# Masked cross-attention plus a top-2 routed FFN in raw Bass: pipelined attention and routing, tokens sorted by expert through DRAM rows, two expert passes

A Trainium2 kernel in raw Bass, reviewed for correctness before it was run.

## The reference

~~~python
import numpy as np
import jax
import jax.numpy as jnp
def _softmax(x, axis=-1):
    return jax.nn.softmax(x, axis=axis)
def _gelu(x):
    return jax.nn.gelu(x, approximate=True)
def _silu(x):
    return jax.nn.silu(x)
def _sigmoid(x):
    return jax.nn.sigmoid(x)
def _layernorm(x, axis=-1, eps=1e-05):
    m = jnp.mean(x, axis=axis, keepdims=True)
    v = jnp.var(x, axis=axis, keepdims=True)
    return (x - m) / jnp.sqrt(v + eps)
def _scatter_add(tgt, idx, src, axis=0):
    return tgt.at[idx].add(src)
def _segment_sum(src, seg, n):
    return jax.ops.segment_sum(src, seg, n)
kernel_name = 'mk_xattn_ffn_d1_seqx_r4_d671fd'
def setup_inputs(seed: int=0):
    np.random.seed(seed)
    _w = jnp.asarray
    def _rec_inputs():
        import jax
        import jax.numpy as jnp
        _rk = jax.random.key(seed)
        x = -0.000125 + 0.9999 * jax.random.normal(jax.random.fold_in(_rk, 1), (64, 128, 512), jnp.float32)
        _lenS = 128 - jax.random.randint(jax.random.fold_in(_rk, 7), (64,), 0, max(1, 128 // 4) + 1, jnp.int32)
        _lenS2 = 128 - jax.random.randint(jax.random.fold_in(_rk, 8), (64,), 0, max(1, 128 // 4) + 1, jnp.int32)
        _ctx_2048P = jax.random.normal(jax.random.fold_in(_rk, 11), (64, 16, 512), jnp.float32)
        _ctx_2048c = jax.random.dirichlet(jax.random.fold_in(_rk, 511), 0.3 * jnp.ones((16,), jnp.float32), (64, 128))
        _ctx_2048t = jnp.einsum('bsk,bkd->bsd', _ctx_2048c, _ctx_2048P)
        _ctx_2048t = _ctx_2048t * jax.lax.rsqrt(jnp.mean(jnp.square(_ctx_2048t)) + 1e-12) * 0.953939
        ctx_2048 = -0.000514642 + 1.00011 * (_ctx_2048t + 0.3 * jax.random.normal(jax.random.fold_in(_rk, 611), (64, 128, 512), jnp.float32))
        _validS = jnp.arange(128)[None, :] < _lenS[:, None]
        _validS2 = jnp.arange(128)[None, :] < _lenS2[:, None]
        _causal = jnp.tril(jnp.ones((128, 128), dtype=bool))
        mask_BxS2_bk0 = jnp.logical_not(jnp.broadcast_to(_validS2[:, :], (64, 128)))
        return (x, ctx_2048, mask_BxS2_bk0)
    x, ctx_2048, mask_BxS2_bk0 = _rec_inputs()
    def _L0_xattn_setup():
        import jax, jax.numpy as jnp
        import numpy as np
        key = jax.random.key(seed)
        k1, k2, k3 = jax.random.split(key, 3)
        B, S, D, M = (8, 512, 512, 128)
        hidden_states = jax.random.normal(k1, (B, S, D), dtype=jnp.float32)
        memory_tokens = jax.random.normal(k2, (B, M, D), dtype=jnp.float32)
        memory_mask = jax.random.randint(k3, (B, M), 0, 2).astype(jnp.bool_)
        return {'hidden_states': hidden_states, 'memory_tokens': memory_tokens, 'memory_mask': memory_mask}
    _L0_xattn_all = _L0_xattn_setup()
    _L0_xattn_in = {k: v for k, v in _L0_xattn_all.items() if k in ()}
    del _L0_xattn_all
    def _L0_ffn_setup():
        import jax, jax.numpy as jnp
        import numpy as np
        B, S, H = (4, 512, 512)
        E = 8
        F = H // E
        TOPK = 2
        LORA_R = 16
        LORA_SCALE = 1.0
        key = jax.random.key(seed)
        ks = jax.random.split(key, 7)
        x = jax.random.normal(ks[0], (B, S, H), dtype=jnp.float32)
        G = jax.random.normal(ks[1], (H, E), dtype=jnp.float32)
        gate_w = jax.random.normal(ks[2], (E, F, H), dtype=jnp.float32) * np.float32(np.sqrt(2.0 / H))
        up_w = jax.random.normal(ks[3], (E, F, H), dtype=jnp.float32) * np.float32(np.sqrt(2.0 / H))
        down_w = jax.random.normal(ks[4], (E, H, F), dtype=jnp.float32) * np.float32(np.sqrt(2.0 / F))
        lora_A = jax.random.normal(ks[5], (E, LORA_R, H), dtype=jnp.float32) * np.float32(np.sqrt(2.0 / H))
        lora_B = jax.random.normal(ks[6], (E, H, LORA_R), dtype=jnp.float32) * np.float32(np.sqrt(2.0 / LORA_R))
        return {'x': x, 'G': G, 'gate_w': gate_w, 'up_w': up_w, 'down_w': down_w, 'lora_A': lora_A, 'lora_B': lora_B}
    _L0_ffn_all = _L0_ffn_setup()
    _L0_ffn_in = {k: v for k, v in _L0_ffn_all.items() if k in ('G', 'gate_w', 'up_w', 'down_w', 'lora_A', 'lora_B')}
    del _L0_ffn_all
    return {'x': x, 'ctx_2048': ctx_2048, 'mask_BxS2_bk0': mask_BxS2_bk0, 'L0_ffn_G': _L0_ffn_in['G'], 'L0_ffn_gate_w': _L0_ffn_in['gate_w'], 'L0_ffn_up_w': _L0_ffn_in['up_w'], 'L0_ffn_down_w': _L0_ffn_in['down_w'], 'L0_ffn_lora_A': _L0_ffn_in['lora_A'], 'L0_ffn_lora_B': _L0_ffn_in['lora_B']}
def reference(x, ctx_2048, mask_BxS2_bk0, L0_ffn_G, L0_ffn_gate_w, L0_ffn_up_w, L0_ffn_down_w, L0_ffn_lora_A, L0_ffn_lora_B):
    import jax
    import jax.numpy as jnp
    def _L0_xattn_ref(hidden_states, memory_tokens, memory_mask):
        import jax, jax.numpy as jnp
        import numpy as np
        B, S, D = hidden_states.shape
        scale = 1.0 / jnp.sqrt(jnp.asarray(D, hidden_states.dtype))
        scores = jnp.einsum('bsd,bmd->bsm', hidden_states, memory_tokens) * scale
        neg_inf = jnp.asarray(-1e+30, scores.dtype)
        scores = jnp.where(memory_mask[:, None, :], scores, neg_inf)
        attn = jax.nn.softmax(scores, axis=-1)
        readout = jnp.einsum('bsm,bmd->bsd', attn, memory_tokens)
        valid_b = jnp.any(memory_mask, axis=-1)
        out = jnp.where(valid_b[:, None, None], readout, jnp.zeros_like(readout))
        return out
    def _L0_ffn_ref(x, G, gate_w, up_w, down_w, lora_A, lora_B):
        import jax, jax.numpy as jnp
        import numpy as np
        B, S, H = (4, 512, 512)
        E = 8
        F = H // E
        TOPK = 2
        LORA_R = 16
        LORA_SCALE = 1.0
        scores = jax.nn.softmax(jnp.einsum('bsh,he->bse', x, G), axis=-1)
        value, indices = jax.lax.top_k(scores, TOPK)
        onehot = jax.nn.one_hot(indices, E, dtype=value.dtype)
        w = jnp.einsum('bsk,bske->bse', value, onehot)
        gate = jax.nn.silu(jnp.einsum('bsh,efh->bsef', x, gate_w))
        up = jnp.einsum('bsh,efh->bsef', x, up_w)
        gated = gate * up
        out = jnp.einsum('bsef,bse,ehf->bsh', gated, w, down_w)
        lr = jnp.einsum('bsh,erh->bser', x, lora_A)
        out = out + LORA_SCALE * jnp.einsum('bser,bse,ehr->bsh', lr, w, lora_B)
        return out
    x = x + _L0_xattn_ref(_layernorm(x, axis=-1), ctx_2048, mask_BxS2_bk0)
    x = x + _L0_ffn_ref(_layernorm(x, axis=-1), L0_ffn_G, L0_ffn_gate_w, L0_ffn_up_w, L0_ffn_down_w, L0_ffn_lora_A, L0_ffn_lora_B)
    return x
_drawn_inputs = setup_inputs
def setup_inputs(seed=0):
    import zlib
    import numpy as np
    out = dict(_drawn_inputs(seed))
    spreads = {}
    factors = {}
    for name, (base, spread) in spreads.items():
        noise = np.random.default_rng([zlib.crc32(name.encode()), seed]).standard_normal(out[name].shape)
        drawn = base * np.exp(spread * noise) if base else spread * noise
        out[name] = jnp.asarray(drawn.astype(out[name].dtype))
    for name, factor in factors.items():
        out[name] = (out[name] * factor).astype(out[name].dtype)
    return out
~~~

## The kernel

A first version; none has passed the check yet.

The kernel runs layernorm, masked cross-attention and the residual add one 128-token tile at a time, software-pipelined over the five engines, and routes the tokens in groups of four tiles. Each finished row, with its statistics, gate weights, row numbers and token id, is scattered into a DRAM array where pairs of experts grow towards each other from the ends of a shared region. A small table then tells every 128-row block its expert and first row. Two passes of 71 blocks apply the first and the second chosen expert, the second pass scattering straight to the output, so each token pays for two experts and not eight.

~~~python
from contextlib import ExitStack
import numpy as np
import concourse.bass as bass
from concourse import mybir
F32 = mybir.dt.float32
BF16 = mybir.dt.bfloat16
I32 = mybir.dt.int32
U32 = mybir.dt.uint32
U8 = mybir.dt.uint8
ALU = mybir.AluOpType
ACT = mybir.ActivationFunctionType
AX = mybir.AxisListType
B, S, D = 64, 128, 512
P = 128
KD = D // P
E, FE, R = 8, 64, 16
TOK = B * S
EPS = 1e-5
BIG = 1e30
SCALE = 1.0 / np.sqrt(float(D))
TB = 4
NB = B // TB
REGION = TOK + 2 * P
NOWHERE = E // 2 * REGION
ROWS = NOWHERE + P
SKIP = 1 << 20
XW, MEAN, RSTD, W1, ROW1, W2, ROW2, TOKEN = 520, 512, 513, 514, 515, 516, 517, 518
ZW, H_AT, META = 1028, D, 2 * D
NMETA = 3
NQ = TOK // P + E - 1
GU = 2 * FE + R
KG = FE + R
WE = KD * GU + D
RX, RC, RE = 9, 4, 16
RI, RO = 4, 6
IDENT, BEFORE, BASE, SIGN, BLOCK0, STEP, IOTA, UPTO, PART, IDS = 0, 128, 256, 264, 272, 280, 288, 296, 360, 361
NCONST = IDS + TB
def xattn_moe(nc, x, cc, mask, wd, g, consts, out):
    with ExitStack() as stack:
        def sb(name, shape, dt=F32):
            return stack.enter_context(nc.sbuf_tensor(name, [P] + shape, dt))
        def sem(name):
            return stack.enter_context(nc.semaphore(name))
        def bank(name):
            return stack.enter_context(nc.psum_tensor(name, [P, 512], F32))
        banks = [bank(f"bank{i}") for i in range(8)]
        xT_ps, sc_ps, pT_ps, h2T_ps = banks[0], banks[1], banks[2], banks[5]
        rd_ps, rt_ps = banks[3:5], banks[6:8]
        hT_ps, gu_ps, gT_ps, y_ps = banks[0:2], banks[2:4], banks[4], banks[5:7]
        wd_sb = sb("wd_sb", [E, WE])
        wd_flat = wd_sb[:].rearrange("p e f -> p (e f)")
        g_sb = sb("g_sb", [KD, E])
        const_sb = sb("const_sb", [NCONST])
        ident = const_sb[:, IDENT:IDENT + P]
        before, ones = sb("before", [P], BF16), sb("ones", [P], BF16)
        nhalf, nhalf4 = sb("nhalf", [1]), sb("nhalf4", [TB])
        pad = sb("pad", [ZW])
        x_sb = sb("x_sb", [RX, D])
        cc_sb = sb("cc_sb", [RC, 2, D])
        mask_sb = sb("mask_sb", [B, S], U8)
        bias, valid, offset = sb("bias", [TB, S]), sb("valid", [B]), sb("offset", [TB])
        st1, mv1, var1, rstd1 = sb("st1", [2, 6]), sb("mv1", [2, TB, 2]), sb("var1", [TB]), sb("rstd1", [2, TB])
        xn, xnT = sb("xn", [2, D]), sb("xnT", [2, KD, P])
        masked, rowmin = sb("masked", [2, S]), sb("rowmin", [2, 1])
        prob, rowsum, rinv = sb("prob", [2, S]), sb("rowsum", [2, 1]), sb("rinv", [2, 1])
        pT = sb("pT", [2, S])
        xe = sb("xe", [RE, XW])
        st2, var2 = sb("st2", [2, 6]), sb("var2", [2, 1])
        h2, h2T = sb("h2", [2, D]), sb("h2T", [2, KD, P])
        top, which = sb("top", [TB, E]), sb("which", [TB, E], U32)
        lexp, lsum, linv = sb("lexp", [TB, E]), sb("lsum", [TB]), sb("linv", [TB])
        hot = sb("hot", [2, TB + 1, 2 * E], BF16)
        place = sb("place", [TB, 2, E])
        counts, blocks = sb("counts", [2, E], I32), sb("blocks", [2, E], I32)
        ends2, ends, past = sb("ends2", [2, E, E]), sb("ends", [2, E]), sb("past", [2, E])
        begins, first_row = sb("begins", [2, E]), sb("first_row", [2, E + 1])
        jump, jumps = sb("jump", [2, E]), sb("jumps", [2])
        expert, table = sb("expert", [2]), sb("table", [4])
        table_i, fill_i = sb("table_i", [4, P], I32), sb("fill_i", [2 * E], I32)
        bi, bo = sb("bi", [RI, ZW]), sb("bo", [RO, ZW])
        hT = sb("hT", [2, KD, P])
        th, t1, gg, ggT = sb("th", [2, FE]), sb("t1", [2, KG]), sb("gg", [2, KG]), sb("ggT", [2, P])
        x1_rows = nc.dram_tensor("x1_rows", (ROWS, XW), F32).ap()
        z_rows = nc.dram_tensor("z_rows", (ROWS, ZW), F32).ap()
        out_rows = out.rearrange("b s d -> (b s) d")
        x_loaded = [sem(f"x_loaded{i}") for i in range(RX)]
        cc_loaded = [sem(f"cc_loaded{i}") for i in range(RC)]
        const_loaded, g_loaded, mask_loaded, wd_loaded = map(sem, ("const_loaded", "g_loaded", "mask_loaded", "wd_loaded"))
        set_up, pad_set, before_ready = sem("set_up"), sem("pad_set"), sem("before_ready")
        st1_done, mv1_ready, rstd1_step, xn_ready = map(sem, ("st1_done", "mv1_ready", "rstd1_step", "xn_ready"))
        xT_done, xnT_ready, scores_done = map(sem, ("xT_done", "xnT_ready", "scores_done"))
        valid_ready, offset_ready, bias_ready = sem("valid_ready"), sem("offset_ready"), sem("bias_ready")
        masked_ready, prob_ready, rinv_ready = map(sem, ("masked_ready", "prob_ready", "rinv_ready"))
        pT_done, pT_ready, readout_done, x1_ready = map(sem, ("pT_done", "pT_ready", "readout_done", "x1_ready"))
        st2_done, mv2_ready, rstd2_step, h2_ready = map(sem, ("st2_done", "mv2_ready", "rstd2_step", "h2_ready"))
        h2T_done, h2T_ready, logits_done = map(sem, ("h2T_done", "h2T_ready", "logits_done"))
        top_ready, which_ready, gap_ready, lexp_ready, hot_ready = map(sem, ("top_ready", "which_ready", "gap_ready", "lexp_ready", "hot_ready"))
        lsum_ready, linv_ready, count_done, place_step, row_ready, seen_ready = map(
            sem, ("lsum_ready", "linv_ready", "count_done", "place_step", "row_ready", "seen_ready"))
        x1_scattered = [sem(f"x1_scattered{i}") for i in range(RE // TB)]
        total_done, tab_step, table_ready, tabT_done, tabT_ready, fill_ready = map(
            sem, ("total_done", "tab_step", "table_ready", "tabT_done", "tabT_ready", "fill_ready"))
        padded1, padded2 = sem("padded1"), sem("padded2")
        block_loaded = [sem(f"block_loaded{i}") for i in range(RI)]
        block_stored = [sem(f"block_stored{i}") for i in range(RO)]
        h_ready, hT_done, hT_ready, gu_done, th_ready, t1_ready, gg_ready, ggT_done, ggT_ready, y_done, meta_ready, z_ready = map(
            sem, ("h_ready", "hT_done", "hT_ready", "gu_done", "th_ready", "t1_ready", "gg_ready", "ggT_done", "ggT_ready",
                  "y_done", "meta_ready", "z_ready"))
        def stored_before(q, s):
            return 16 * len(range(s, q, RO))
        block = stack.enter_context(nc.Block())
        @block.sync
        def _(sp):
            def load_x(n):
                if n >= RX:
                    sp.wait_ge(x1_ready, n - RX + 1)
                sp.dma_start(x_sb[:, n % RX, :], x[n]).then_inc(x_loaded[n % RX], 16)
            def load_cc(n):
                if n >= RC:
                    sp.wait_ge(readout_done, n - RC + 1)
                sp.dma_start(cc_sb[:, n % RC, :, :], cc[n]).then_inc(cc_loaded[n % RC], 16)
            load_x(0)
            load_x(1)
            load_x(2)
            load_x(3)
            sp.dma_start(const_sb[:], consts).then_inc(const_loaded, 16)
            load_cc(0)
            for m in range(4):
                n = B // 4
                sp.dma_start(mask_sb[:, m * n:(m + 1) * n, :], mask[m * n:(m + 1) * n].partition_broadcast(P)).then_inc(mask_loaded, 16)
                if m == 0:
                    load_x(4)
                    load_cc(1)
                    sp.dma_start(g_sb[:], g).then_inc(g_loaded, 16)
            load_x(5)
            load_cc(2)
            load_x(6)
            load_cc(3)
            load_x(7)
            load_x(8)
            for n in range(4, B):
                load_cc(n)
                if n + 5 < B:
                    load_x(n + 5)
                if n % 2 == 0 and n // 2 - 2 < E:
                    e = n // 2 - 2
                    sp.dma_start(wd_sb[:, e, :], wd[:, e, :]).then_inc(wd_loaded, 16)
            def fill(rows, width, k, filled):
                for e in range(E):
                    at = sp.value_load(fill_i[0:1, k * E + e:k * E + e + 1], min_val=0, max_val=NOWHERE - P)
                    sp.dma_start(rows[bass.ds(at, P), :], pad[:, 0:width]).then_inc(filled, 16)
                sp.dma_start(rows[NOWHERE:NOWHERE + P, :], pad[:, 0:width]).then_inc(filled, 16)
            def load_block(q, rows, width):
                k, at = divmod(q, NQ)
                first = sp.value_load(table_i[0:1, 2 + k, at:at + 1], min_val=0, max_val=NOWHERE)
                if q >= RI:
                    sp.wait_ge(z_ready, q - RI + 1)
                sp.dma_start(bi[:, q % RI, 0:width], rows[bass.ds(first, P), :]).then_inc(block_loaded[q % RI], 16)
            sp.wait_ge(pad_set, 2)
            sp.wait_ge(fill_ready, 1)
            fill(x1_rows, XW, 0, padded1)
            sp.wait_ge(tabT_ready, 1)
            for i in range(RE // TB):
                sp.wait_ge(x1_scattered[i], 16 * RE * (B // RE) // (RE // TB))
            sp.wait_ge(padded1, 16 * (E + 1))
            for q in range(NQ):
                load_block(q, x1_rows, XW)
                if q == 3:
                    fill(z_rows, ZW, 1, padded2)
            sp.wait_ge(padded2, 16 * (E + 1))
            for s in range(RO):
                sp.wait_ge(block_stored[s], stored_before(NQ, s))
            for q in range(NQ, 2 * NQ):
                load_block(q, z_rows, ZW)
            for s in range(RO):
                sp.wait_ge(block_stored[s], stored_before(2 * NQ, s))
        @block.tensor
        def _(pe):
            def turn_x(n):
                pe.wait_ge(xn_ready, n + 1)
                if n >= 1:
                    pe.wait_ge(xnT_ready, n)
                for k in range(KD):
                    mm = pe.transpose(xT_ps[:, k * P:(k + 1) * P], xn[:, n % 2, k * P:(k + 1) * P], ident)
                mm.then_inc(xT_done, 1)
            def scores(n):
                pe.wait_ge(xnT_ready, n + 1)
                pe.wait_ge(cc_loaded[n % RC], 16 * (n // RC + 1))
                if n >= 1:
                    pe.wait_ge(masked_ready, n)
                for k in range(KD):
                    mm = pe.matmul(sc_ps[:, 0:S], xnT[:, n % 2, k, :], cc_sb[:, n % RC, 1, k * S:(k + 1) * S], start=(k == 0), stop=(k == KD - 1))
                mm.then_inc(scores_done, 1)
            def turn_prob(n):
                pe.wait_ge(prob_ready, n + 1)
                if n >= 1:
                    pe.wait_ge(pT_ready, n)
                pe.transpose(pT_ps[:, 0:S], prob[:, n % 2, :], ident).then_inc(pT_done, 1)
            def readout(n):
                pe.wait_ge(pT_ready, n + 1)
                if n >= 2:
                    pe.wait_ge(x1_ready, n - 1)
                pe.matmul(rd_ps[n % 2][:], pT[:, n % 2, :], cc_sb[:, n % RC, 0, :], start=True, stop=True).then_inc(readout_done, 1)
            def turn_h2(n):
                pe.wait_ge(h2_ready, n + 1)
                if n >= 1:
                    pe.wait_ge(h2T_ready, n)
                for k in range(KD):
                    mm = pe.transpose(h2T_ps[:, k * P:(k + 1) * P], h2[:, n % 2, k * P:(k + 1) * P], ident)
                mm.then_inc(h2T_done, 1)
            def logits(n):
                m, b = divmod(n, TB)
                pe.wait_ge(h2T_ready, n + 1)
                if n == 0:
                    pe.wait_ge(g_loaded, 16)
                if b == 0 and m >= 2:
                    pe.wait_ge(place_step, 3 * (m - 2) + 1)
                for k in range(KD):
                    mm = pe.matmul(rt_ps[m % 2][:, b * E:(b + 1) * E], h2T[:, n % 2, k, :], g_sb[:, k, :], start=(k == 0), stop=(k == KD - 1))
                mm.then_inc(logits_done, 1)
            def rank(m):
                i, width = m % 2, 2 * E
                counted = rt_ps[i][:, 64:64 + TB * width]
                pe.wait_ge(hot_ready, m + 1)
                pe.wait_ge(seen_ready, m + 1)
                if m == 0:
                    pe.wait_ge(before_ready, 1)
                chosen = hot[:, i, 0:TB, :].rearrange("p b f -> p (b f)")
                pe.matmul(counted, before[:], chosen, start=True, stop=False)
                for back in range(1, TB):
                    pe.matmul(counted[:, back * width:], ones[:], chosen[:, 0:(TB - back) * width], start=False, stop=False)
                pe.matmul(counted, ones[:], hot[:, i, TB:TB + 1, :].broadcast_to([P, TB, width]), start=False, stop=True).then_inc(count_done, 1)
            pe.wait_ge(const_loaded, 16)
            for t in range(B + 8):
                if t < B:
                    turn_x(t)
                if 0 <= t - 4 < B:
                    logits(t - 4)
                if t >= 9 and (t - 9) % TB == 0 and (t - 9) // TB < NB:
                    rank((t - 9) // TB)
                if 0 <= t - 1 < B:
                    turn_prob(t - 1)
                if t < B:
                    scores(t)
                if 0 <= t - 3 < B:
                    turn_h2(t - 3)
                if 0 <= t - 1 < B:
                    readout(t - 1)
            rank(NB - 1)
            pe.wait_ge(seen_ready, NB + 1)
            pe.matmul(rt_ps[NB % 2][:, 0:2 * E], ones[:], hot[:, NB % 2, TB, :], start=True, stop=True).then_inc(total_done, 1)
            pe.wait_ge(table_ready, 1)
            for k in range(4):
                mm = pe.matmul(rt_ps[1][0:1, k * P:(k + 1) * P], table[:, k:k + 1], ident, start=True, stop=True)
            mm.then_inc(tabT_done, 1)
            def turn_h(q):
                if q < NQ:
                    pe.wait_ge(h_ready, q + 1)
                    h = bo[:, q % RO, H_AT:H_AT + D]
                else:
                    pe.wait_ge(block_loaded[q % RI], 16 * (q // RI + 1))
                    h = bi[:, q % RI, H_AT:H_AT + D]
                if q >= 2:
                    pe.wait_ge(hT_ready, q - 1)
                for k in range(KD):
                    mm = pe.transpose(hT_ps[q % 2][:, k * P:(k + 1) * P], h[:, k * P:(k + 1) * P], ident)
                mm.then_inc(hT_done, 1)
            def expert_at(q):
                k, at = divmod(q, NQ)
                return pe.value_load(table_i[0:1, k, at:at + 1], min_val=0, max_val=(E - 1) * WE)
            def gate_up(q, at):
                pe.wait_ge(hT_ready, q + 1)
                if q >= 2:
                    pe.wait_ge(gg_ready, q - 1)
                for k in range(KD):
                    mm = pe.matmul(gu_ps[q % 2][:, 0:GU], hT[:, q % 2, k, :], wd_flat[:, bass.ds(at + k * GU, GU)], start=(k == 0), stop=(k == KD - 1))
                mm.then_inc(gu_done, 1)
            def turn_gated(q):
                pe.wait_ge(gg_ready, q + 1)
                if q >= 1:
                    pe.wait_ge(ggT_ready, q)
                pe.transpose(gT_ps[0:KG, 0:P], gg[:, q % 2, :], ident).then_inc(ggT_done, 1)
            def down(q, at):
                pe.wait_ge(ggT_ready, q + 1)
                if q >= 2:
                    pe.wait_ge(z_ready, q - 1)
                pe.matmul(y_ps[q % 2][:], ggT[0:KG, q % 2, :], wd_flat[0:KG, bass.ds(at + KD * GU, D)], start=True, stop=True).then_inc(y_done, 1)
            pe.wait_ge(tabT_ready, 1)
            pe.wait_ge(wd_loaded, 16 * E)
            experts = {}
            for t in range(2 * NQ + 2):
                if t < 2 * NQ:
                    experts[t] = expert_at(t)
                if 0 <= t - 2:
                    turn_gated(t - 2)
                if t < 2 * NQ:
                    turn_h(t)
                if 0 <= t - 1 < 2 * NQ:
                    gate_up(t - 1, experts[t - 1])
                if 0 <= t - 2:
                    down(t - 2, experts.pop(t - 2))
        @block.scalar
        def _(act):
            def keep_xT(n):
                act.wait_ge(xT_done, n + 1)
                if n >= 2:
                    act.wait_ge(scores_done, n - 1)
                act.copy(xnT[:, n % 2, :, :], xT_ps[:].rearrange("p (k s) -> p k s", k=KD)).then_inc(xnT_ready, 1)
            def keep_pT(n):
                act.wait_ge(pT_done, n + 1)
                if n >= 2:
                    act.wait_ge(readout_done, n - 1)
                act.activation(pT[:, n % 2, :], pT_ps[:, 0:S], ACT.Copy, scale=valid[:, n:n + 1]).then_inc(pT_ready, 1)
            def keep_h2T(n):
                act.wait_ge(h2T_done, n + 1)
                if n >= 2:
                    act.wait_ge(logits_done, n - 1)
                act.copy(h2T[:, n % 2, :, :], h2T_ps[:].rearrange("p (k s) -> p k s", k=KD)).then_inc(h2T_ready, 1)
            def mask_bias(m):
                act.wait_ge(offset_ready, m + 1)
                if m >= 1:
                    act.wait_ge(masked_ready, TB * m)
                for b in range(TB):
                    copy = act.activation(bias[:, b, :], mask_sb[:, TB * m + b, :], ACT.Identity, scale=BIG, bias=offset[:, b:b + 1])
                copy.then_inc(bias_ready, 1)
            def softmax_exp(n):
                act.wait_ge(masked_ready, n + 1)
                if n >= 2:
                    act.wait_ge(pT_done, n - 1)
                    act.wait_ge(rinv_ready, n - 1)
                act.activation(prob[:, n % 2, :], masked[:, n % 2, :], ACT.Exp, scale=-1.0, bias=rowmin[:, n % 2, :],
                               accum_out=rowsum[:, n % 2, :]).then_inc(prob_ready, 1)
            def router_exp(m):
                act.wait_ge(gap_ready, m + 1)
                act.activation(lexp[:], top[:], ACT.Exp).then_inc(lexp_ready, 1)
            act.wait_ge(const_loaded, 16)
            act.copy(before[:], const_sb[:, BEFORE:BEFORE + P]).then_inc(before_ready, 1)
            for t in range(B + 8):
                if t < B and t % TB == 0:
                    mask_bias(t // TB)
                if t < B:
                    keep_xT(t)
                if 0 <= t - 1 < B:
                    keep_pT(t - 1)
                if 0 <= t - 3 < B:
                    keep_h2T(t - 3)
                if t < B:
                    softmax_exp(t)
                if t >= 8 and (t - 8) % TB == 0 and (t - 8) // TB < NB:
                    router_exp((t - 8) // TB)
            router_exp(NB - 1)
            act.wait_ge(tabT_done, 1)
            act.copy(table_i[0:1, :, :], rt_ps[1][0:1, :].rearrange("p (k q) -> p k q", k=4)).then_inc(tabT_ready, 1)
            def keep_hT(q):
                act.wait_ge(hT_done, q + 1)
                if q >= 2:
                    act.wait_ge(gu_done, q - 1)
                act.copy(hT[:, q % 2, :, :], hT_ps[q % 2][:].rearrange("p (k s) -> p k s", k=KD)).then_inc(hT_ready, 1)
            def half_tanh(q):
                act.wait_ge(gu_done, q + 1)
                if q >= 2:
                    act.wait_ge(t1_ready, q - 1)
                act.activation(th[:, q % 2, :], gu_ps[q % 2][:, 0:FE], ACT.Tanh, scale=0.5).then_inc(th_ready, 1)
            def keep_gated(q):
                act.wait_ge(ggT_done, q + 1)
                if q >= 2:
                    act.wait_ge(y_done, q - 1)
                act.copy(ggT[0:KG, q % 2, :], gT_ps[0:KG, 0:P]).then_inc(ggT_ready, 1)
            for t in range(2 * NQ + 2):
                if 0 <= t - 2:
                    keep_gated(t - 2)
                if t < 2 * NQ:
                    keep_hT(t)
                if 0 <= t - 1 < 2 * NQ:
                    half_tanh(t - 1)
        @block.vector
        def _(dve):
            def stats_x(n):
                m, b = divmod(n, TB)
                dve.wait_ge(x_loaded[n % RX], 16 * (n // RX + 1))
                if n >= 2:
                    dve.wait_ge(mv1_ready, n - 1)
                dve.bn_stats(st1[:, n % 2, :], x_sb[:, n % RX, :]).then_inc(st1_done, 1)
                if m >= 2:
                    dve.wait_ge(xn_ready, n - 2 * TB + 1)
                dve.wait_ge(st1_done, n + 1)
                dve.bn_aggr(mv1[:, m % 2, b, :], st1[:, n % 2, :]).then_inc(mv1_ready, 1)
            def any_valid(m):
                tiles = slice(TB * m, TB * m + TB)
                if m % (NB // 4) == 0:
                    dve.wait_ge(mask_loaded, 16 * (m // (NB // 4) + 1))
                dve.tensor_reduce(valid[:, tiles], mask_sb[:, tiles, :], AX.X, ALU.max).then_inc(valid_ready, 1)
                dve.wait_ge(valid_ready, m + 1)
                if m >= 1:
                    dve.wait_ge(bias_ready, m)
                dve.tensor_scalar(offset[:], valid[:, tiles], -BIG, None, ALU.mult).then_inc(offset_ready, 1)
            def normalise_x(n):
                m, b = divmod(n, TB)
                dve.wait_ge(rstd1_step, 2 * m + 2)
                if n >= 2:
                    dve.wait_ge(xT_done, n - 1)
                dve.tensor_scalar(xn[:, n % 2, :], x_sb[:, n % RX, :], mv1[:, m % 2, b, 0:1], rstd1[:, m % 2, b:b + 1],
                                  ALU.subtract, ALU.mult).then_inc(xn_ready, 1)
            def mask_scores(n):
                dve.wait_ge(scores_done, n + 1)
                dve.wait_ge(bias_ready, n // TB + 1)
                if n >= 2:
                    dve.wait_ge(prob_ready, n - 1)
                dve.tensor_tensor_reduce(masked[:, n % 2, :], sc_ps[:, 0:S], bias[:, n % TB, :], -SCALE, 3e38, ALU.add, ALU.min,
                                         rowmin[:, n % 2, :]).then_inc(masked_ready, 1)
            def row_weights(n):
                dve.wait_ge(prob_ready, n + 1)
                if n >= 2:
                    dve.wait_ge(x1_ready, n - 1)
                dve.reciprocal(rinv[:, n % 2, :], rowsum[:, n % 2, :]).then_inc(rinv_ready, 1)
            def add_readout(n):
                m, b = divmod(n, TB)
                dve.wait_ge(rinv_ready, n + 1)
                dve.wait_ge(readout_done, n + 1)
                if n >= RE and b == 0:
                    slots = RE // TB
                    dve.wait_ge(x1_scattered[m % slots], 16 * TB * (m // slots))
                dve.scalar_tensor_tensor(out=xe[:, n % RE, 0:D], in0=rd_ps[n % 2][:], scalar=rinv[:, n % 2, :], in1=x_sb[:, n % RX, :],
                                         op0=ALU.mult, op1=ALU.add).then_inc(x1_ready, 1)
            def stats_x1(n):
                dve.wait_ge(x1_ready, n + 1)
                if n >= 2:
                    dve.wait_ge(mv2_ready, n - 1)
                dve.bn_stats(st2[:, n % 2, :], xe[:, n % RE, 0:D]).then_inc(st2_done, 1)
                dve.wait_ge(st2_done, n + 1)
                dve.bn_aggr(xe[:, n % RE, MEAN:RSTD + 1], st2[:, n % 2, :]).then_inc(mv2_ready, 1)
            def normalise_x1(n):
                dve.wait_ge(rstd2_step, 2 * n + 2)
                if n >= 2:
                    dve.wait_ge(h2T_done, n - 1)
                dve.tensor_scalar(h2[:, n % 2, :], xe[:, n % RE, 0:D], xe[:, n % RE, MEAN:MEAN + 1], xe[:, n % RE, RSTD:RSTD + 1],
                                  ALU.subtract, ALU.mult).then_inc(h2_ready, 1)
            def slots_of(m):
                at = TB * m % RE
                return slice(at, at + TB)
            def pick(m):
                ps = rt_ps[m % 2]
                dve.wait_ge(logits_done, TB * m + TB)
                if m >= 1:
                    dve.wait_ge(lexp_ready, m)
                for b in range(TB):
                    op = dve.max(top[:, b, :], ps[:, b * E:(b + 1) * E])
                op.then_inc(top_ready, 1)
                dve.wait_ge(top_ready, m + 1)
                if m >= 1:
                    dve.wait_ge(hot_ready, m)
                for b in range(TB):
                    op = dve.max_index(which[:, b, :], top[:, b, :], ps[:, b * E:(b + 1) * E])
                op.then_inc(which_ready, 1)
            def choose(m):
                dve.wait_ge(which_ready, m + 1)
                dve.tensor_tensor(hot[:, m % 2, 0:TB, :].rearrange("p b (k e) -> p b k e", k=2),
                                  which[:, :, 0:2].rearrange("p b (k o) -> p b k o", o=1).broadcast_to([P, TB, 2, E]),
                                  const_sb[:, IOTA:IOTA + E].rearrange("p (b k e) -> p b k e", b=1, k=1).broadcast_to([P, TB, 2, E]),
                                  ALU.is_equal).then_inc(hot_ready, 1)
                dve.tensor_tensor(top[:], top[:], top[:, :, 0:1].broadcast_to([P, TB, E]), ALU.subtract).then_inc(gap_ready, 1)
            def seen(m):
                dve.wait_ge(hot_ready, m + 1)
                with nc.allow_low_precision(reason="counts of at most B tokens are exact in bf16"):
                    dve.tensor_reduce(hot[:, 1 - m % 2, TB, :], hot[:, m % 2, :, :].rearrange("p b f -> p f b"), AX.X, ALU.add).then_inc(seen_ready, 1)
            def weigh(m):
                dve.wait_ge(lexp_ready, m + 1)
                dve.tensor_reduce(lsum[:], lexp[:], AX.X, ALU.add).then_inc(lsum_ready, 1)
                dve.wait_ge(lsum_ready, m + 1)
                dve.reciprocal(linv[:], lsum[:]).then_inc(linv_ready, 1)
                dve.wait_ge(linv_ready, m + 1)
                dve.scalar_tensor_tensor(out=xe[:, slots_of(m), W1:W2 + 1:2], in0=lexp[:, :, 0:2], scalar=0.5,
                                         in1=linv[:].rearrange("p (b o) -> p b o", o=1).broadcast_to([P, TB, 2]),
                                         op0=ALU.mult, op1=ALU.mult)
            def locate(m):
                ps = rt_ps[m % 2][:, 64:64 + 2 * E * TB].rearrange("p (b k e) -> p (b k) e", b=TB, k=2)
                base = const_sb[:, BASE:BASE + E].rearrange("p (b e) -> p b e", b=1).broadcast_to([P, 2 * TB, E])
                sign = const_sb[:, SIGN:SIGN + E].rearrange("p (b e) -> p b e", b=1).broadcast_to([P, 2 * TB, E])
                spots = place[:].rearrange("p b k e -> p (b k) e")
                dve.wait_ge(count_done, m + 1)
                if m >= 1:
                    dve.wait_ge(row_ready, m)
                dve.tensor_tensor(spots, ps, sign, ALU.mult).then_inc(place_step, 1)
                dve.wait_ge(place_step, 3 * m + 1)
                dve.tensor_tensor(spots, spots, base, ALU.add).then_inc(place_step, 1)
                dve.wait_ge(place_step, 3 * m + 2)
                dve.tensor_tensor(place[:], place[:], hot[:, m % 2, 0:TB, :].rearrange("p b (k e) -> p b k e", k=2), ALU.mult).then_inc(place_step, 1)
                dve.tensor_scalar(xe[:, slots_of(m), TOKEN].bitcast(I32), const_sb[:, IDS:IDS + TB], float(TB * P * m), None, ALU.add)
                dve.wait_ge(place_step, 3 * m + 3)
                with nc.allow_low_precision(reason="one row number and zeros, exact in float32"):
                    dve.tensor_reduce(xe[:, slots_of(m), ROW1:ROW2 + 1:2].bitcast(I32), place[:], AX.X, ALU.add).then_inc(row_ready, 1)
            dve.memset(hot[:, 0, TB, :], 0.0).then_inc(seen_ready, 1)
            for n in range(4):
                stats_x(n)
            dve.wait_ge(const_loaded, 16)
            any_valid(0)
            normalise_x(0)
            for t in range(B + 8):
                if t + 4 < B:
                    stats_x(t + 4)
                if t + 1 < B:
                    normalise_x(t + 1)
                if 0 <= t - 2 < B:
                    normalise_x1(t - 2)
                m, part = divmod(t - 8, TB)
                if m >= 0:
                    if part == 0:
                        pick(m)
                        choose(m)
                        seen(m)
                    if part == 1:
                        weigh(m)
                        locate(m)
                if t % TB == 2 and t // TB + 1 < NB:
                    any_valid(t // TB + 1)
                if t < B:
                    mask_scores(t)
                if 0 <= t - 1 < B:
                    row_weights(t - 1)
                    add_readout(t - 1)
                    stats_x1(t - 1)
            pick(NB - 1)
            choose(NB - 1)
            seen(NB - 1)
            weigh(NB - 1)
            locate(NB - 1)
            def of_expert(at):
                return const_sb[:, at:at + E].rearrange("p (k e) -> p k e", k=1).broadcast_to([P, 2, E])
            total = rt_ps[NB % 2][:, 0:2 * E].rearrange("p (k e) -> p k e", k=2)
            upto = const_sb[:, UPTO:UPTO + E * E].rearrange("p (k e f) -> p k e f", k=1, e=E).broadcast_to([P, 2, E, E])
            q_here = const_sb[:, PART:PART + 1]
            dve.memset(first_row[:, :, E], float(NOWHERE))
            dve.wait_ge(total_done, 1)
            dve.tensor_scalar(counts[:], total, float(P - 1), None, ALU.add).then_inc(tab_step, 1)
            dve.tensor_tensor(begins[:], total, of_expert(SIGN), ALU.mult).then_inc(tab_step, 1)
            dve.wait_ge(tab_step, 1)
            dve.tensor_scalar(blocks[:], counts[:], 7, None, ALU.logical_shift_right).then_inc(tab_step, 1)
            dve.wait_ge(tab_step, 2)
            dve.tensor_tensor(fill_i[:].rearrange("p (k e) -> p k e", k=2), begins[:], of_expert(BLOCK0), ALU.add).then_inc(fill_ready, 1)
            dve.wait_ge(tab_step, 3)
            dve.tensor_tensor(ends2[:], blocks[:].rearrange("p k (o e) -> p k o e", o=1).broadcast_to([P, 2, E, E]), upto, ALU.mult).then_inc(tab_step, 1)
            dve.wait_ge(tab_step, 4)
            dve.tensor_reduce(ends[:], ends2[:], AX.X, ALU.add).then_inc(tab_step, 1)
            dve.wait_ge(tab_step, 5)
            dve.wait_ge(fill_ready, 1)
            dve.tensor_tensor(begins[:], ends[:], blocks[:], ALU.subtract).then_inc(tab_step, 1)
            dve.tensor_scalar(past[:], ends[:], q_here, None, ALU.is_le).then_inc(tab_step, 1)
            dve.wait_ge(tab_step, 6)
            dve.scalar_tensor_tensor(out=begins[:], in0=begins[:], scalar=q_here, in1=of_expert(STEP), op0=ALU.subtract, op1=ALU.mult).then_inc(tab_step, 1)
            dve.wait_ge(tab_step, 7)
            dve.tensor_reduce(expert[:], past[:], AX.X, ALU.add).then_inc(tab_step, 1)
            dve.wait_ge(tab_step, 8)
            dve.tensor_tensor(first_row[:, :, 0:E], begins[:], of_expert(BLOCK0), ALU.add).then_inc(tab_step, 1)
            dve.wait_ge(tab_step, 9)
            dve.tensor_scalar(table[:, 0:2], expert[:], float(E - 1), float(WE), ALU.min, ALU.mult).then_inc(tab_step, 1)
            dve.wait_ge(tab_step, 10)
            dve.tensor_tensor(jump[:], first_row[:, :, 1:], first_row[:, :, 0:E], ALU.subtract).then_inc(tab_step, 1)
            dve.wait_ge(tab_step, 12)
            dve.tensor_tensor(jump[:], jump[:], past[:], ALU.mult).then_inc(tab_step, 1)
            dve.wait_ge(tab_step, 13)
            dve.tensor_reduce(jumps[:], jump[:], AX.X, ALU.add).then_inc(tab_step, 1)
            dve.wait_ge(tab_step, 14)
            dve.tensor_tensor(table[:, 2:4], jumps[:], first_row[:, :, 0], ALU.add).then_inc(table_ready, 1)
            def normalise(q):
                i, o = q % RI, q % RO
                dve.wait_ge(block_loaded[i], 16 * (q // RI + 1))
                if q >= RO:
                    dve.wait_ge(block_stored[o], stored_before(q, o))
                dve.tensor_scalar(bo[:, o, H_AT:H_AT + D], bi[:, i, 0:D], bi[:, i, MEAN:MEAN + 1], bi[:, i, RSTD:RSTD + 1],
                                  ALU.subtract, ALU.mult).then_inc(h_ready, 1)
            def gated(q):
                j = q % 2
                dve.wait_ge(th_ready, q + 1)
                if q >= 2:
                    dve.wait_ge(gg_ready, q - 1)
                dve.scalar_tensor_tensor(out=t1[:, j, 0:FE], in0=th[:, j, :], scalar=1.0, in1=gu_ps[j][:, 0:FE],
                                         op0=ALU.add, op1=ALU.mult).then_inc(t1_ready, 1)
                dve.wait_ge(t1_ready, q + 1)
                if q >= 2:
                    dve.wait_ge(ggT_done, q - 1)
                dve.tensor_tensor(gg[:, j, :], t1[:, j, :], gu_ps[j][:, FE:GU], ALU.mult).then_inc(gg_ready, 1)
            def add_expert(q):
                i, o = q % RI, q % RO
                meta, w = (W2, W1) if q < NQ else (META, META)
                if q >= NQ:
                    dve.wait_ge(block_stored[o], stored_before(q, o))
                dve.tensor_copy(bo[:, o, META:META + NMETA].bitcast(I32), bi[:, i, meta:meta + NMETA].bitcast(I32)).then_inc(meta_ready, 1)
                dve.wait_ge(y_done, q + 1)
                dve.scalar_tensor_tensor(out=bo[:, o, 0:D], in0=y_ps[q % 2][:], scalar=bi[:, i, w:w + 1], in1=bi[:, i, 0:D],
                                         op0=ALU.mult, op1=ALU.add).then_inc(z_ready, 1)
            dve.memset(t1[:, :, FE:KG], 2.0)
            normalise(0)
            for t in range(2 * NQ + 2):
                if t + 1 < NQ:
                    normalise(t + 1)
                if 0 <= t - 1 < 2 * NQ:
                    gated(t - 1)
                if 0 <= t - 2:
                    add_expert(t - 2)
        @block.gpsimd
        def _(pool):
            def rstd_x(m):
                pool.wait_ge(mv1_ready, TB * m + TB)
                if m >= 1:
                    pool.wait_ge(rstd1_step, 2 * m)
                pool.tensor_scalar(var1[:], mv1[:, m % 2, :, 1], EPS, None, ALU.add).then_inc(rstd1_step, 1)
                pool.wait_ge(rstd1_step, 2 * m + 1)
                if m >= 2:
                    pool.wait_ge(xn_ready, TB * (m - 1))
                pool.tensor_tensor(rstd1[:, m % 2, :], var1[:], nhalf4[:], ALU.pow).then_inc(rstd1_step, 1)
            def rstd_x1(n):
                at = xe[:, n % RE, RSTD:RSTD + 1]
                pool.wait_ge(mv2_ready, n + 1)
                if n >= 2:
                    pool.wait_ge(rstd2_step, 2 * (n - 1))
                pool.tensor_scalar(var2[:, n % 2, :], at, EPS, None, ALU.add).then_inc(rstd2_step, 1)
                pool.wait_ge(rstd2_step, 2 * n + 1)
                pool.tensor_tensor(at, var2[:, n % 2, :], nhalf[:], ALU.pow).then_inc(rstd2_step, 1)
            def scatter_x1(n):
                m = n // TB
                pool.wait_ge(row_ready, m + 1)
                pool.indirect_dma_start(
                    out=x1_rows[:, :], out_offset=bass.IndirectOffsetOnAxis(ap=xe[:, n % RE, ROW1:ROW1 + 1].bitcast(I32), axis=0),
                    in_=xe[:, n % RE, :], in_offset=None, bounds_check=ROWS - 1, oob_is_err=False).then_inc(x1_scattered[m % (RE // TB)], 16)
            def scatter_block(q, rows, nrows, width, at):
                o = q % RO
                pool.wait_ge(z_ready, q + 1)
                pool.wait_ge(meta_ready, q + 1)
                pool.indirect_dma_start(
                    out=rows, out_offset=bass.IndirectOffsetOnAxis(ap=bo[:, o, META + at:META + at + 1].bitcast(I32), axis=0),
                    in_=bo[:, o, 0:width], in_offset=None, bounds_check=nrows - 1, oob_is_err=False).then_inc(block_stored[o], 16)
            pool.memset(nhalf[:], -0.5)
            pool.memset(nhalf4[:], -0.5).then_inc(set_up, 1)
            pool.memset(ones[:], 1.0).then_inc(set_up, 1)
            pool.memset(pad[:], 0.0).then_inc(pad_set, 1)
            pool.wait_ge(set_up, 2)
            rstd_x(0)
            pool.wait_ge(pad_set, 1)
            pool.memset(pad[:, ROW2:ROW2 + 1].bitcast(I32), SKIP)
            pool.memset(pad[:, META + 1:META + 3].bitcast(I32), SKIP).then_inc(pad_set, 1)
            for t in range(B + 8):
                if t % TB == 3 and t // TB + 1 < NB:
                    rstd_x(t // TB + 1)
                if 0 <= t - 1 < B:
                    rstd_x1(t - 1)
                if 0 <= t - 10:
                    scatter_x1(t - 10)
            for n in range(B - 2, B):
                scatter_x1(n)
            for q in range(2 * NQ):
                if q < NQ:
                    scatter_block(q, z_rows[:, :], ROWS, ZW, 1)
                else:
                    scatter_block(q, out_rows, TOK, D, 2)
def kernel(x, ctx_2048, mask_BxS2_bk0, L0_ffn_G, L0_ffn_gate_w, L0_ffn_up_w, L0_ffn_down_w, L0_ffn_lora_A, L0_ffn_lora_B):
    import concourse.bacc as bacc
    from concourse.bass_utils import run_bass_kernel_spmd
    x, ctx = np.asarray(x), np.asarray(ctx_2048)
    mask = np.asarray(mask_BxS2_bk0)
    by_feature = ctx.transpose(0, 2, 1).reshape(B, KD, P, S).transpose(0, 2, 1, 3).reshape(B, P, D)
    cc = np.concatenate([ctx, by_feature], 2).reshape(B, P, 2, D)
    into = np.concatenate([np.asarray(w) for w in (L0_ffn_gate_w, L0_ffn_up_w, L0_ffn_lora_A)], 1)
    into = into.transpose(2, 0, 1).reshape(KD, P, E, GU).transpose(1, 2, 0, 3).reshape(P, E, KD * GU)
    back = np.concatenate([np.asarray(w).transpose(2, 0, 1) for w in (L0_ffn_down_w, L0_ffn_lora_B)], 0)
    wd = np.concatenate([into, np.concatenate([back, np.zeros((P - KG, E, D), np.float32)], 0)], 2)
    g = np.asarray(L0_ffn_G).reshape(KD, P, E).transpose(1, 0, 2)
    consts = np.zeros((P, NCONST), np.float32)
    consts[:, IDENT:IDENT + P] = np.eye(P)
    consts[:, BEFORE:BEFORE + P] = np.triu(np.ones((P, P)), 1)
    low, odd = np.arange(E) // 2 * REGION, np.arange(E) % 2
    consts[:, BASE:BASE + E] = low + odd * (REGION - 1)
    consts[:, SIGN:SIGN + E] = 1 - 2 * odd
    consts[:, BLOCK0:BLOCK0 + E] = low + odd * (REGION - P)
    consts[:, STEP:STEP + E] = P * (2 * odd - 1)
    consts[:, IOTA:IOTA + E] = np.arange(E)
    consts[:, UPTO:UPTO + E * E] = np.tril(np.ones((E, E))).reshape(-1)
    consts[:, PART] = np.arange(P)
    consts[:, IDS:IDS + TB] = np.arange(P)[:, None] + P * np.arange(TB)
    arrays = {"x": x, "cc": cc, "mask": mask, "wd": wd, "g": g, "consts": consts}
    arrays = {f"in_{n}": np.ascontiguousarray(a) for n, a in arrays.items()}
    nc = bacc.Bacc("TRN2", target_bir_lowering=False, num_devices=1)
    args = [nc.dram_tensor(n, a.shape, mybir.dt.from_np(a.dtype), kind="ExternalInput").ap() for n, a in arrays.items()]
    args.append(nc.dram_tensor("out_x", (B, S, D), F32, kind="ExternalOutput").ap())
    xattn_moe(nc, *args)
    return run_bass_kernel_spmd(nc, [arrays], core_ids=[0]).results[0]["out_x"]
~~~

## The check

The check is the build for the chip, then a run in the instruction-level simulator with its race detector on. The run must end, and the outputs must be finite and agree with the reference within bounds. The ways it can end:

A. it passes
B. a data race: two accesses to the same memory (SBUF, PSUM or DRAM) that nothing orders, a PSUM bank conflict among them
C. a semaphore race: a wait that different increments can meet, or an increment or clear that is not ordered with a wait and can change what the wait sees
D. deadlock or hang: instructions wait on each other for ever, whether the build finds the cycle, the simulator stops, or the run times out
E. NaN or inf turns up in an output or on the way
F. wrong values: finite, but they differ from the reference by more than the check allows
G. a read of memory that was never written or still holds another tile's data, or an access out of bounds
H. the build refuses the kernel: no space, an operand or instruction that the hardware rules do not allow, or a check of the builder such as low-precision accumulation
I. the chip stops the program with an error

## The review, before the run

**Routing groups at the end of the attention loops (least trust).** PE, ACT, DVE and Pool loop `for t in range(B + 8)`, so t runs from 0 to 71.
- On DVE, `divmod(t - 8, TB)` gives m = 15, part 0 at t = 68 and part 1 at t = 69. Group 15 is therefore picked, chosen, counted, weighed and located inside the loop.
- ACT meets `(t - 8) // TB < NB` at t = 68, and PE calls `rank(15)` at t = 69.
- After the loops the code again calls `rank(NB - 1)`, `router_exp(NB - 1)` and `pick/choose/seen/weigh/locate(NB - 1)`. Group 15 runs twice, with thresholds the first run has already met.

What orders the second run:
- The second `rank(15)` waits for `hot_ready` 16 and `seen_ready` 16, both already reached. It rewrites `rt_ps[1][:, 64:128]` while the loop's `locate(15)` may be reading it. PE does not wait on `place_step`. The Trainium skill's PSUM page counts a PE write and a VectorE access to one bank and quadrant at the same time as a collision.
- The second `router_exp(15)` waits for `gap_ready` 16, already reached. It writes `lexp` while the first `weigh(15)` reads it, and reads `top` while the second `pick` rewrites it.
- The second `choose` writes `hot[:, 1, 0:TB, :]` while the second `rank` reads it.
- The second `weigh` and `locate` write `xe` columns while scatters released by the first `row_ready` 16 read them.
- Same-engine waits such as `top_ready` 16 no longer cover the second `max`.

The values would repeat, but the accesses are unordered.

**Boundary between the expert passes.** At t = 71 PE issues `turn_h(71)` before `gate_up(70)`. It waits for `block_loaded[3]` at 16·18 = 288, while the first pass supplies 17 loads, 272. SP issues load 71 only after `block_stored[4]` reaches 192, which includes block 70. Block 70 needs `down(70)`, at PE t = 72. That is a cycle, so the run would hang here if it got this far. The duplicated group comes earlier in time.

**`mask_loaded`.** Four DMAs share it and are in flight together, yet `any_valid` waits for 16, 32 and 48. The skill's DMA page warns that a later transfer's increments can fill such a count. Every other partly waited stream has a semaphore per slot or group. This would be a semaphore fault, and an earlier one, if the detector does not treat DMAs of one queue as ordered.

**Unwritten columns.** `xe` column 519 and `bo` column 1027 are never written but are scattered and reloaded. No compute reads them, so NaN there reaches no result.

**Checked and found safe.**
- SBUF is about 200 KB per partition against about 208 KiB usable. There are 89 semaphores.
- `x_sb`, `cc_sb`, `xn`, `xnT`, `prob`, `pT`, `h2` and `h2T` reuse are each covered by a consumer's count.
- `xe` reuse waits for 16·TB·(m//4) on the group's scatter semaphore.
- `ones` reaches PE through `set_up`, `rstd1_step` and `xn_ready`.
- Accumulation groups in `rt_ps` are never open together.
- Block count: the sum of ceilings is at most 71 = NQ. The even and odd regions, plus 128 pad rows each, fit in 8448.
- `tab_step` increments 1 to 14 match their waits.
- Pad rows carry zero weight and SKIP.
- `blocks`, `first_row` and the telescoped `jump` select the right expert.
- (tanh(g/2)+1)·g, with 2.0 for the LoRA columns and half weights, equals the reference.
- Mask bias cancels to exactly 0 for kept positions. Rows with no kept position are zeroed by `valid`.

**Build doubts.** These are the bool mask through `from_np`, the broadcast 3-D moving operand in `rank`, and the argument order of `tensor_tensor_reduce`.

Chances: A 2%, B 45%, C 23%, D 13%, E 4%, F 1%, G 3%, H 8%, I 1%.

Forecast: B

## The result

The version failed with a semaphore race.

~~~text
SemaphoreRace: DVE (I-14798) waits for semaphore $115 mask_loaded >= 16, which can be met by SP (I-58) (incremented it to 16) and also by SP (I-64) (incremented it to 64): on hardware the wait may pass after either.
~~~

## The repair

A later version passed the same check. Against the failing version:

~~~diff
--- before.py
+++ after.py
@@ -31,6 +31,7 @@
 GU = 2 * FE + R
 KG = FE + R
 WE = KD * GU + D
+TICKS = 2 * (NQ + 2)
 RX, RC, RE = 9, 4, 16
 RI, RO = 4, 6
 IDENT, BEFORE, BASE, SIGN, BLOCK0, STEP, IOTA, UPTO, PART, IDS = 0, 128, 256, 264, 272, 280, 288, 296, 360, 361
@@ -85,7 +86,8 @@
         out_rows = out.rearrange("b s d -> (b s) d")
         x_loaded = [sem(f"x_loaded{i}") for i in range(RX)]
         cc_loaded = [sem(f"cc_loaded{i}") for i in range(RC)]
-        const_loaded, g_loaded, mask_loaded, wd_loaded = map(sem, ("const_loaded", "g_loaded", "mask_loaded", "wd_loaded"))
+        const_loaded, g_loaded, wd_loaded = map(sem, ("const_loaded", "g_loaded", "wd_loaded"))
+        mask_loaded = [sem(f"mask_loaded{i}") for i in range(4)]
         set_up, pad_set, before_ready = sem("set_up"), sem("pad_set"), sem("before_ready")
         st1_done, mv1_ready, rstd1_step, xn_ready = map(sem, ("st1_done", "mv1_ready", "rstd1_step", "xn_ready"))
         xT_done, xnT_ready, scores_done = map(sem, ("xT_done", "xnT_ready", "scores_done"))
@@ -108,6 +110,9 @@
                   "y_done", "meta_ready", "z_ready"))
         def stored_before(q, s):
             return 16 * len(range(s, q, RO))
+        def in_tick(t, stage):
+            k, q = divmod(t - stage, NQ + 2)
+            return k * NQ + q if 0 <= k < 2 and q < NQ else None
         block = stack.enter_context(nc.Block())
         @block.sync
         def _(sp):
@@ -127,7 +132,7 @@
             load_cc(0)
             for m in range(4):
                 n = B // 4
-                sp.dma_start(mask_sb[:, m * n:(m + 1) * n, :], mask[m * n:(m + 1) * n].partition_broadcast(P)).then_inc(mask_loaded, 16)
+                sp.dma_start(mask_sb[:, m * n:(m + 1) * n, :], mask[m * n:(m + 1) * n].partition_broadcast(P)).then_inc(mask_loaded[m], 16)
                 if m == 0:
                     load_x(4)
                     load_cc(1)
@@ -246,7 +251,6 @@
                     turn_h2(t - 3)
                 if 0 <= t - 1 < B:
                     readout(t - 1)
-            rank(NB - 1)
             pe.wait_ge(seen_ready, NB + 1)
             pe.matmul(rt_ps[NB % 2][:, 0:2 * E], ones[:], hot[:, NB % 2, TB, :], start=True, stop=True).then_inc(total_done, 1)
             pe.wait_ge(table_ready, 1)
@@ -288,17 +292,18 @@
             pe.wait_ge(tabT_ready, 1)
             pe.wait_ge(wd_loaded, 16 * E)
             experts = {}
-            for t in range(2 * NQ + 2):
-                if t < 2 * NQ:
-                    experts[t] = expert_at(t)
-                if 0 <= t - 2:
-                    turn_gated(t - 2)
-                if t < 2 * NQ:
-                    turn_h(t)
-                if 0 <= t - 1 < 2 * NQ:
-                    gate_up(t - 1, experts[t - 1])
-                if 0 <= t - 2:
-                    down(t - 2, experts.pop(t - 2))
+            for t in range(TICKS):
+                turn, into, back = in_tick(t, 0), in_tick(t, 1), in_tick(t, 2)
+                if turn is not None:
+                    experts[turn] = expert_at(turn)
+                if back is not None:
+                    turn_gated(back)
+                if turn is not None:
+                    turn_h(turn)
+                if into is not None:
+                    gate_up(into, experts[into])
+                if back is not None:
+                    down(back, experts.pop(back))
         @block.scalar
         def _(act):
             def keep_xT(n):
@@ -332,7 +337,7 @@
                                accum_out=rowsum[:, n % 2, :]).then_inc(prob_ready, 1)
             def router_exp(m):
                 act.wait_ge(gap_ready, m + 1)
-                act.activation(lexp[:], top[:], ACT.Exp).then_inc(lexp_ready, 1)
+                act.activation(lexp[:], lexp[:], ACT.Exp).then_inc(lexp_ready, 1)
             act.wait_ge(const_loaded, 16)
             act.copy(before[:], const_sb[:, BEFORE:BEFORE + P]).then_inc(before_ready, 1)
             for t in range(B + 8):
@@ -348,7 +353,6 @@
                     softmax_exp(t)
                 if t >= 8 and (t - 8) % TB == 0 and (t - 8) // TB < NB:
                     router_exp((t - 8) // TB)
-            router_exp(NB - 1)
             act.wait_ge(tabT_done, 1)
             act.copy(table_i[0:1, :, :], rt_ps[1][0:1, :].rearrange("p (k q) -> p k q", k=4)).then_inc(tabT_ready, 1)
             def keep_hT(q):
@@ -366,13 +370,14 @@
                 if q >= 2:
                     act.wait_ge(y_done, q - 1)
                 act.copy(ggT[0:KG, q % 2, :], gT_ps[0:KG, 0:P]).then_inc(ggT_ready, 1)
-            for t in range(2 * NQ + 2):
-                if 0 <= t - 2:
-                    keep_gated(t - 2)
-                if t < 2 * NQ:
-                    keep_hT(t)
-                if 0 <= t - 1 < 2 * NQ:
-                    half_tanh(t - 1)
+            for t in range(TICKS):
+                turn, into, back = in_tick(t, 0), in_tick(t, 1), in_tick(t, 2)
+                if back is not None:
+                    keep_gated(back)
+                if turn is not None:
+                    keep_hT(turn)
+                if into is not None:
+                    half_tanh(into)
         @block.vector
         def _(dve):
             def stats_x(n):
@@ -388,7 +393,7 @@
             def any_valid(m):
                 tiles = slice(TB * m, TB * m + TB)
                 if m % (NB // 4) == 0:
-                    dve.wait_ge(mask_loaded, 16 * (m // (NB // 4) + 1))
+                    dve.wait_ge(mask_loaded[m // (NB // 4)], 16)
                 dve.tensor_reduce(valid[:, tiles], mask_sb[:, tiles, :], AX.X, ALU.max).then_inc(valid_ready, 1)
                 dve.wait_ge(valid_ready, m + 1)
                 if m >= 1:
@@ -458,7 +463,7 @@
                                   which[:, :, 0:2].rearrange("p b (k o) -> p b k o", o=1).broadcast_to([P, TB, 2, E]),
                                   const_sb[:, IOTA:IOTA + E].rearrange("p (b k e) -> p b k e", b=1, k=1).broadcast_to([P, TB, 2, E]),
                                   ALU.is_equal).then_inc(hot_ready, 1)
-                dve.tensor_tensor(top[:], top[:], top[:, :, 0:1].broadcast_to([P, TB, E]), ALU.subtract).then_inc(gap_ready, 1)
+                dve.tensor_tensor(lexp[:], top[:], top[:, :, 0:1].broadcast_to([P, TB, E]), ALU.subtract).then_inc(gap_ready, 1)
             def seen(m):
                 dve.wait_ge(hot_ready, m + 1)
                 with nc.allow_low_precision(reason="counts of at most B tokens are exact in bf16"):
@@ -519,11 +524,6 @@
                     row_weights(t - 1)
                     add_readout(t - 1)
                     stats_x1(t - 1)
-            pick(NB - 1)
-            choose(NB - 1)
-            seen(NB - 1)
-            weigh(NB - 1)
-            locate(NB - 1)
             def of_expert(at):
                 return const_sb[:, at:at + E].rearrange("p (k e) -> p k e", k=1).broadcast_to([P, 2, E])
             total = rt_ps[NB % 2][:, 0:2 * E].rearrange("p (k e) -> p k e", k=2)
@@ -590,13 +590,14 @@
                                          op0=ALU.mult, op1=ALU.add).then_inc(z_ready, 1)
             dve.memset(t1[:, :, FE:KG], 2.0)
             normalise(0)
-            for t in range(2 * NQ + 2):
+            for t in range(TICKS):
+                into, back = in_tick(t, 1), in_tick(t, 2)
                 if t + 1 < NQ:
                     normalise(t + 1)
-                if 0 <= t - 1 < 2 * NQ:
-                    gated(t - 1)
-                if 0 <= t - 2:
-                    add_expert(t - 2)
+                if into is not None:
+                    gated(into)
+                if back is not None:
+                    add_expert(back)
         @block.gpsimd
         def _(pool):
             def rstd_x(m):
@@ -631,6 +632,8 @@
                     in_=bo[:, o, 0:width], in_offset=None, bounds_check=nrows - 1, oob_is_err=False).then_inc(block_stored[o], 16)
             pool.memset(nhalf[:], -0.5)
             pool.memset(nhalf4[:], -0.5).then_inc(set_up, 1)
+            pool.memset(xe[:, :, TOKEN + 1:XW], 0.0)
+            pool.memset(bo[:, :, META + NMETA:ZW], 0.0)
             pool.memset(ones[:], 1.0).then_inc(set_up, 1)
             pool.memset(pad[:], 0.0).then_inc(pad_set, 1)
             pool.wait_ge(set_up, 2)
~~~

## Which parts matter

Each of these was run through the same check:

- the repair without its part at lines 249 to 335 (from `rank(NB - 1)`) of the failing version: produced NaN or inf ("NonfiniteError: dt.float32@top_set:[[32, 128], [1, 32]]_acted has 1 nonfinite elements, 0.0244140625%")
- the repair without its part at lines 351 to 375 (from `router_exp(NB - 1)`) of the failing version: failed with a data race ("RaceCondition: Single-core race (core 0) / READ(lexp) without proper synchronization with prior op WRITE(lexp) which is Activation instruction #337, but this READ is only synchronized with Activation instructions through #336. / Prior Instruction I-13491 : ACT Activation wait:S[gap_ready]>=16 out=[dt.float32@lexp_set:[[32, 128], [1, 32]]] in=[dt.float32@lexp_set:[[32, 128], [1, 32]], 0, 1, 0] func=ActivationFunctionType.Exp  update:S[lexp_ready]++1")
- the repair without its part at lines 522 to 634 (from `pick(NB - 1)`) of the failing version: read memory that it had not written, or went out of bounds ("RuntimeError: Attempt to read data for sbuf tensor xe (id: 32) accessed memory that's partially uninitialized")

## Why

**The fault.** Four mask DMAs add to one semaphore, `.then_inc(mask_loaded, 16)` in SP's `for m in range(4)`. SP issues all four with no wait on an earlier one between them.

DVE waits on partial counts, `dve.wait_ge(mask_loaded, 16 * (m // (NB // 4) + 1))`. With `NB // 4` equal to 4, the wait occurs at groups 0, 4, 8 and 12, with thresholds 16, 32, 48 and 64. Only 64, the total, requires all increments. Each smaller threshold can be filled partly by a later DMA.

The message names the first of these. `any_valid(0)`, called before DVE's main loop, waits for `mask_loaded >= 16`. SP I-58 brings the count to 16 in issue order and I-64 brings it to 64, so they are the first and fourth mask loads. Between them in the code lie `load_x(4)`, `load_cc(1)`, the `g` load and two mask loads, which fits the numbering. A count of 16 therefore does not prove that the first quarter of `mask_sb` has landed.

`wd_loaded`, `padded1` and `padded2` are shared too, but are waited on only at their full totals.

**What removes it.** Three lines of the repair do:
- the list `mask_loaded = [sem(f"mask_loaded{i}") for i in range(4)]`;
- `.then_inc(mask_loaded[m], 16)`;
- `dve.wait_ge(mask_loaded[m // (NB // 4)], 16)`.

Each semaphore now has one DMA, and 16 is its whole count. That is a cure: the wait now proves the data it guards. No run leaves these lines out. All three partial runs kept them, and none reported the semaphore race.

**The other parts** have nothing to do with this message, but parts of them are needed for a pass.
- Without lines 522 to 634 the simulator refuses a read of `xe`. The part holds `pool.memset(xe[:, :, TOKEN + 1:XW], 0.0)`. Column 519 has no other writer, and `scatter_x1` reads the whole 520-column row. `bo` column 1027 is alike in the code, but the message names only `xe`.
- Without lines 351 to 375 there is a data race on `lexp`. Leaving that part out restores the second `router_exp(NB - 1)` on ACT. Group 15 already runs inside the loop, and the repeat waits on `gap_ready` 16, which is already met.
- Without lines 249 to 335 a value is not finite. This arises from mixing versions: `router_exp` reads `top` again while the repaired `choose` puts the shifted logits in `lexp`, so raw logits go to Exp. It does not show that the failing version overflows.

**What the evidence does not settle.** `TICKS` and `in_tick` address the boundary between the two expert passes. In the old PE order, `turn_h(71)` at t = 71 precedes `down(70)` at t = 72. The first waits for load 71, which SP issues only after block 70 is stored, and block 70 needs `down(70)`. With `in_tick`, `down(70)` falls at t = 72 and `turn_h(71)` at t = 73. No run isolates this hang, so it is read from code (not run).

Nor does any run show whether the move from `top` to `lexp` was needed. The old `choose` wrote `top` in place while broadcasting `top[:, :, 0:1]` from the same buffer. The failing version with only the three mask lines changed was not run, so which of the other faults would come next is open.

## On a chip

It can do harm. The Trainium skill's DMA page says that a DMA's increments come separately from the SDMA engines it uses, that completion is not first-in first-out per issuing engine, and that a shared semaphore was seen on trn2 to pass with some partitions still stale. Here `any_valid` could then reduce bytes of `mask_sb` not yet loaded and give wrong `valid` and `offset` values; this was not run on a chip.

## The review in hindsight

The review named the cause but chose another letter. It listed the `mask_loaded` waits for 16, 32 and 48, gave the right mechanism, and noted that other partly waited streams have a semaphore per slot or group.

The step that went wrong is "This would be a semaphore fault, and an earlier one, if the detector does not treat DMAs of one queue as ordered." The condition was correct, but it left the matter open, while the rule it had just cited settles it for the hardware: increments of DMAs in flight together mix, whatever queue issued them. The message shows that the detector follows the hardware here. `any_valid(0)` stands before DVE's main loop, and the repeated group 15 comes after t = 68, so C deserved the forecast over B.

A second step fell short: "No compute reads them, so NaN there reaches no result." That holds for the values, but the check also refuses the read itself. The scatter reads column 519, and the run without lines 522 to 634 stopped on a read of partially uninitialised `xe`. Here the unwritten byte needed only a reader, and a DMA source is one.

The concern over the repeated group was sound: the run that restored ACT's repeat raced on `lexp`. The pass-boundary cycle is in the code, but no run reached it.

## What to carry to other kernels

When several DMAs in flight together share a semaphore, no wait on it short of the sum of all their increments proves that a given one of them has landed. A wait for one DMA's share needs a semaphore that no other DMA in flight increments, unless that other is ordered after the first DMA's increments or after the wait. In software-pipelined loops, count whether the last group already runs inside the loop before adding a call after it, because its waits will already be met. When a DMA sends whole padded rows, check that each column it reads has a writer, even if nothing uses the value.
